# A change to a kernel

A Trainium2 kernel in raw Bass. Each change is traced through the code before it is run; then its result is given, and at the end why.

## The inputs

From the reference program:

~~~python
kernel_name = 'mk_prb_d1_jaxref_r8_3d9be5'
~~~

The reference program's inputs, by name, type and shape:

~~~text
L0_attn_x: float32 [16, 256, 128]
L0_attn_Wq: float32 [8, 8]
L0_attn_Wk: float32 [8, 8]
L0_attn_Wv: float32 [8, 8]
L0_ffn_gate_w: float32 [128, 16]
L0_ffn_gate_b: float32 [16]
L0_ffn_w1: float32 [16, 128, 176]
L0_ffn_b1: float32 [16, 176]
L0_ffn_w3: float32 [16, 128, 176]
L0_ffn_b3: float32 [16, 176]
L0_ffn_w2: float32 [16, 176, 128]
L0_ffn_b2: float32 [16, 128]
L0_ffn_sw1: float32 [128, 352]
L0_ffn_sb1: float32 [352]
L0_ffn_sw3: float32 [128, 352]
L0_ffn_sb3: float32 [352]
L0_ffn_sw2: float32 [352, 128]
L0_ffn_sb2: float32 [128]
~~~

## The kernel

This version passes the check below. Parts that the changes do not touch are left out, as marked.

~~~python
import concourse.bass as bass
from concourse import mybir
from contextlib import ExitStack
ALU = mybir.AluOpType
ACT = mybir.ActivationFunctionType
AX = mybir.AxisListType
F32 = mybir.dt.float32
F32R = mybir.dt.float32r
BF16 = mybir.dt.bfloat16
I32 = mybir.dt.int32
U32 = mybir.dt.uint32
P = 128
C, T = 16, 256
N = C * T
NT = N // P
GT = 4
NG = NT // GT
GW = GT * P
QT = 2 * GT
POOLED = (4, 5)
HT = NT // 2
H, D = 16, 8
NE, F = 16, 176
FH = F // 2
FP = 96
SP3 = 112
F2 = 2 * F
SF = 352
# ... lines 29 to 35 stand in the diff
UP_BANK = (0, 2)
X_BANK, AT_BANK, DN_BANK = (2, 5), (7, 4), 6
ROW = P + 16
TOK, CWT = P + 1, P + 2
RS = N // P + 1
ND = NS - 2 * N // P
NSL = NE * RS + ND
NZ = NE + ND
CL, NC = 2, NT // 2
YX = 8
DONE = (HT, HT + 8, HT + 12, HT + 14, NT)
LV = len(DONE) + 1
TAIL = tuple((c, 2) for c in range(0, C - 2, 2)) + ((C - 2, 1), (C - 1, 1))
# ... lines 49 to 69 stand in the diff
WQ = NE * F2 // NW
NBIAS = NE * F2
K_ID, K_BLK, K_U, K_ONE = 0, 128, 256, 384
K_REV = 512
K_SLOT = K_REV + NE
K_EOFF = K_SLOT + 1
# ... lines 76 to 83 stand in the diff
K_SB = K_GB + NE
K_HL = K_SB + 2 * NB
K_FIN = K_HL + NE
K_FINB = K_FIN + UN
KW = K_FINB + UN
WARM = 9
NY = 2 * N + NZ * P
class Chain:
    def __init__(self, eng, sem):
        self.eng, self.sem, self.base, self.n = eng, sem, 0, 0
    def did(self, ins):
        ins.then_inc(self.sem, 1)
        self.n += 1
    def sync(self, ins=None):
        if ins is not None:
            self.did(ins)
        self.eng.wait_ge(self.sem, self.base + self.n)
# ... lines 101 to 104 left out
def build(nc, d):
    ctx = ExitStack()
    with ctx:
        def sb(name, shape, dt=F32):
            return ctx.enter_context(nc.sbuf_tensor(name, shape, dt))
        def sem(name):
            return ctx.enter_context(nc.semaphore(name))
        xslot = nc.dram_tensor("xslot", (NSL * P, ROW), F32).ap()
# ... lines 113 to 118 stand in the diff
        X = sb("X", [P, NT, P])
        XR = sb("XR", [P, NT, ROW])
        xnT = sb("xnT", [P, N])
# ... lines 122 to 127 left out
        fzb = sb("fzb", [P, NZ * ROW])
        fz = fzb[:]
        xsum = sb("xsum", [P, C])
# ... lines 131 to 135 left out
        gw, gb = kc[:, K_GW:K_GW + NE], kc[0:1, K_GB:K_GB + NE]
        sbc = kc[:, K_SB:K_SB + 2 * NB].rearrange("p (c k) -> p c k", k=2)
        fw = sb("fw", [P, NE * (F2 + 2 * P)])
# ... lines 139 to 144 stand in the diff
        w13l = sb("w13l", [P, NE * F2], F32R)
        rxh = sb("rxh", [P, 4, P], F32R)
        rxl = sb("rxl", [P, 4, P], F32R)
# ... lines 148 to 153 stand in the diff
        gate = sb("gate", [P, 8, NT * NE])
        lg, ex, lg2, m1, m2, eq = (gate[:, k].rearrange("p (t e) -> p t e", e=NE) for k in range(6))
        keep = gate[:, 7, 0:NE * HT].rearrange("p (e t) -> p e t", t=HT)
        Vb = gate[:, 0:4].rearrange("p k w -> p (k w)").rearrange("p (c e) -> p c e", c=C)
        sm = sb("sm", [P, 8, NT])
        se = gate[:, 6, 0:3 * LV * NE].rearrange("p (k w) -> p k w", k=3)
        mxa = sb("mxa", [P, 2 * H])
# ... lines 161 to 167 left out
        fin = sb("fin", [1, len(FINAL) * UN], I32)
        finf = sb("finf", [1, len(FINAL) * UN])
        sS = sb("sS", [P, 2, NB, GW])
        sG = w13l[:].bitcast(F32)[:, 0:2 * NB * GW].rearrange("p (b c w) -> p b c w", b=2, c=NB)
        vS = sb("vS", [C, P])
        def landing(c, w):
            flat, n = (XR[:].rearrange("p t r -> p (t r)"), c) if c < YX else (xnT, c - YX)
            return flat[:, n * 2 * CL * P:(n + w) * 2 * CL * P].rearrange("p (t k e) -> p t k e", k=2, e=P)
# ... lines 176 to 186 stand in the diff
        rev_b = kc[:, K_REV:K_REV + NE].rearrange("p (a e) -> p a e", a=1).to_broadcast([P, HT, NE])
# ... lines 188 to 194 stand in the diff
        s_var, s_std, s_rs, s_xn, s_xp, s_tp, s_xt = (sem(n) for n in ("s_var", "s_std", "s_rs", "s_xn", "s_xp", "s_tp", "s_xt"))
        s_gl, s_y, s_pr, s_m2 = (sem(n) for n in ("s_gl", "s_y", "s_pr", "s_m2"))
        s_lg, s_dl, s_ds, s_exg, s_exa, s_v, s_vs = (sem(n) for n in ("s_lg", "s_dl", "s_ds", "s_exg", "s_exa", "s_v", "s_vs"))
        s_cum, s_tot, s_rk, s_em, s_idx, s_cw, s_pad, s_sl, s_slt = (
            sem(n) for n in ("s_cum", "s_tot", "s_rk", "s_em", "s_idx", "s_cw", "s_pad", "s_sl", "s_slt"))
        s_up, s_sg, s_si, s_sm, s_z, s_za = (sem(n) for n in ("s_up", "s_sg", "s_si", "s_sm", "s_z", "s_za"))
        s_at, s_ax = sem("s_at"), sem("s_ax")
        k_s1, k_r1 = (sem(n) for n in ("k_s1", "k_r1"))
        d_sc = [[[sem(f"d_sc{k}{h}{q}") for q in range(2)] for h in range(2)] for k in range(2)]
        d_rx = [sem(f"d_rx{u}") for u in range(UN)]
        d_y = [sem(f"d_y{u}") for u in range(UN)]
        r_tp, r_xh, r_xl, r_up, r_sg, r_a, r_at, r_att, r_dn, r_y = (
            sem(n) for n in ("r_tp", "r_xh", "r_xl", "r_up", "r_sg", "r_a", "r_at", "r_att", "r_dn", "r_y"))
        d_yl = [sem(f"d_yl{i}") for i in range(len(TAIL))]
        d_o = sem("d_o")
# ... lines 210 to 216 stand in the diff
        y_v = ydram[0:2 * N, :].rearrange("(p t k) e -> p t k e", t=NT, k=2)
        xs_v = xslot.rearrange("(s p) r -> s p r", p=P)
        def steps(run, between={}):
# ... lines 220 to 231 left out
        block = ctx.enter_context(nc.Block(no_gpsimd_drain=True))
        @block.sync
        def _(sp):
# ... lines 235 to 242 stand in the diff
            for g in range(4, NG):
                load_x(g)
            sp.dma_start(wbd[:].rearrange("p a b -> p (a b)"), d["wqk"]).then_inc(l_ws, 16)
# ... lines 246 to 255 stand in the diff
                sp.dma_start(bdram[k].rearrange("(p w) -> p w", p=P), part[:].bitcast(F32)).then_inc(d_bst, 16)
            sp.wait_ge(s_vs, 1)
            sp.dma_start(vdram.rearrange("a (c e) -> (a c) e", c=C), vS[:]).then_inc(d_vs, 16)
            pad = sp.alloc_register("pad")
            sp.wait_ge(s_pad, 1)
            for e in range(NE):
                sp.reg_load(pad, padr[0:1, e:e + 1])
                row = sp.snap(pad, min_val=e * RS * P, max_val=e * RS * P + N)
# ... lines 264 to 267 left out
            sp.dma_start(Vb.rearrange("p c e -> p (c e)"), vdram.to_broadcast([P, C * P])).then_inc(d_vb, 16)
            sp.wait_ge(d_bst, 32)
            sp.wait_ge(d_fill, 16 + 16 * NE)
            sp.dma_start(w13h[WP:P, :].bitcast(F32), bdram[0:1, :]).then_inc(d_bup, 16)
            sp.wait_ge(s_sm, 2 * NB)
            sp.dma_start(w13l[WP:P, :].bitcast(F32), bdram[1:2, :]).then_inc(d_bup, 16)
# ... lines 274 to 277 left out
            held = [sp.alloc_register(f"slot{v}") for v in range(HELD)]
            def load(j, u, used):
                at = slice(j, j + 1) if isinstance(j, int) else bass.ds(j, 1)
                sp.reg_load(held[u % HELD], emi[1:2, at])
                if used is not None:
# ... lines 283 to 289 stand in the diff
                load(u, u, None)
            sp.wait_ge(s_fin, 1)
            last = {}
            for n, i in enumerate(FINAL):
                last[i] = {}
                for j in range(NS - UN, COVER[FINAL[i] - 1]):
                    k = n * UN + j - (NS - UN)
                    last[i][j] = sp.value_load(fin[0:1, k:k + 1], min_val=16 * (j // UN), max_val=16 * (j // UN + 1))
            scattered(1)
            def fetch(i):
                c, w = TAIL[i]
                sp.dma_start(landing(c, w), y_v[:, c * CL:(c + w) * CL, :, :]).then_inc(d_yl[i], 16)
# ... lines 302 to 312 stand in the diff
            def store_added(i):
                c, w = TAIL[i]
                sp.wait_ge(s_l2, 2 * LOOP_ADDS.index(i) + 2)
                sp.dma_start(out_v[:, c:c + w, :],
                             X[:, c * CL:(c + w) * CL, :].rearrange("p (c b) e -> p c (b e)", b=CL)).then_inc(d_o, 16)
            landed(6)
            fetch(6)
            landed(7)
            fetch(7)
            landed(8)
            fetch(8)
            for i in LOOP_ADDS:
                store_added(i)
            for i in (7, 8):
                c, w = TAIL[i]
                sp.wait_ge(s_f2, TAIL_DVE.index(i) + 1)
                sp.dma_start(out_v[:, c:c + w, :],
                             X[:, c * CL:(c + w) * CL, :].rearrange("p (c b) e -> p c (b e)", b=CL)).then_inc(d_o, 16)
            for j in range(NS - UN, NS):
                sp.wait_ge(d_y[j % UN], 16 * (j // UN + 1))
            sp.wait_ge(d_o, 16 * len(TAIL))
        @block.gpsimd
        def _(pool):
# ... lines 336 to 338 left out
            ch.sync(pool.memset(keep, 1.0))
            pool.memset(keep[:, :, 0:1], 0.0).then_inc(k_keep, 1)
# ... lines 341 to 346 stand in the diff
            pool.tensor_copy(obf[:], kc[:, K_ONE:K_ONE + P]).then_inc(k_bf, 1)
            pool.wait_ge(k_fz, 1)
            pool.tensor_copy(fz.rearrange("p (s r) -> p s r", r=ROW)[:, :, TOK:TOK + 1].bitcast(I32),
                             kc[:, K_PAD:K_PAD + NZ].bitcast(I32).rearrange("p (s a) -> p s a", a=1)).then_inc(k_fz, 1)
            ch.did(pool.tensor_copy(XR[:, :, TOK:TOK + 1].bitcast(I32),
                                    kc[:, K_TOK:K_TOK + NT].bitcast(I32).rearrange("p (s a) -> p s a", a=1)))
            ch.did(pool.tensor_copy(alt[:, :, 0:1].bitcast(I32),
                                    kc[:, K_TOK2:K_TOK2 + NT].bitcast(I32).rearrange("p (s a) -> p s a", a=1)))
            pool.wait_ge(l_ws, 16)
            pool.tensor_tensor(wbd[:], wbd[:], kc[:, K_BLK:K_BLK + P].rearrange("p (a b) -> p a b", a=1)
                               .to_broadcast([P, 3, P]), ALU.mult).then_inc(k_wbd, 1)
            for g in POOLED:
                pool.wait_ge(s_rs, g // 2 + 1)
                for t in range(g * GT, (g + 1) * GT):
# ... lines 361 to 366 stand in the diff
                for k in range(2):
                    pool.wait_ge(s_idx, 2 * h + k + 1)
                    pool.wait_ge(s_cw, 2 * h + k + 1)
                    for q in range(2):
                        part = slice(h * HT + q * QT, h * HT + (q + 1) * QT)
# ... lines 372 to 374 left out
                        for t in range(part.start, part.stop):
                            if n in PACE_UP:
# ... lines 377 to 384 stand in the diff
                                                    XR[:, t, :], None).then_inc(d_sc[k][h][q], 16)
                            n += 1
            for p in range(NP):
                pool.wait_ge(r_y, p + 1)
                for j in range(2 * p, 2 * p + width(p)):
                    v = j % UN
                    gate()
                    pool.indirect_dma_start(ydram, bass.IndirectOffsetOnAxis(ap=RX[:, v, TOK:TOK + 1].bitcast(I32), axis=0),
                                            yb[:, v, :], None).then_inc(d_y[v], 16)
        @block.vector
        def _(dve):
            ch = Chain(dve, cd)
            def stats(g):
                dve.wait_ge(l_x[g], 16)
                for t in range(g * GT, (g + 1) * GT):
                    ins = dve.bn_stats(st[:, t, :], X[:, t, :])
                ch.sync(ins)
                for t in range(g * GT, (g + 1) * GT):
                    ins = dve.bn_aggr(mv[:, t, :], st[:, t, :])
                ins.then_inc(s_var, 1)
# ... lines 405 to 408 left out
            def norm(g):
                dve.wait_ge(s_rs, g // 2 + 1)
                for t in range(g * GT, (g + 1) * GT):
                    ins = dve.tensor_scalar(XR[:, t, 0:P], X[:, t, :], mv[:, t, 0:1], rstd[:, t:t + 1],
                                            ALU.subtract, ALU.mult)
                ins.then_inc(s_xn, 1)
            def half(h):
                return slice(h * HT, (h + 1) * HT)
            def flat(v, h):
                return v[:, half(h)].rearrange("p t e -> p (t e)")
            def first(h):
                v = half(h)
                at = PS[:, G_BANK[h], 0:HT * NE].rearrange("p (t e) -> p t e", e=NE)
                dve.wait_ge(s_gl, (h + 1) * NG // 2)
                ch.sync(dve.tensor_reduce(sm[:, MX, v], at, AX.X, ALU.max))
                dve.tensor_tensor(lg[:, v], at, over_e(sm[:, MX, v]), ALU.subtract).then_inc(s_dl, 1)
# ... lines 425 to 431 left out
            def second(h):
                v = half(h)
                dve.tensor_reduce(sm[:, MX2, v], lg2[:, v], AX.X, ALU.max).then_inc(s_m2, 1)
# ... lines 435 to 443 left out
            def weigh(h):
# ... lines 445 to 449 left out
                dve.tensor_tensor(alt[:, v, 1:2], sm[:, CW2, v].rearrange("p (t a) -> p t a", a=1),
                                  XR[:, v, CWT:CWT + 1], ALU.mult).then_inc(s_cw, 1)
            def rank(h):
                dve.wait_ge(k_keep, 1)
                dve.tensor_tensor_scan(cum[:, h].rearrange("p e t -> p (e t)"), keep.rearrange("p e t -> p (e t)"),
                                       mbf[:, h].rearrange("p e t -> p (e t)"), 0.0, ALU.mult, ALU.add).then_inc(s_cum, 1)
            def index(k, h):
# ... lines 457 to 463 left out
                dve.tensor_reduce(idx[:, k, v], eq[:, v], AX.X, ALU.max).then_inc(s_idx, 1)
            dve.memset(eps[:], EPS).then_inc(k_warm, 1)
            dve.memset(prod[:, 0, 0:2 * P], 1.0).then_inc(k_warm, 1)
            dve.memset(sS[96:128, :, 2, :], 1.0).then_inc(k_s1, 1)
# ... lines 468 to 493 left out
            dve.tensor_tensor(blo[:], braw[:], bhi[:].bitcast(F32), ALU.subtract).then_inc(k_bl, 1)
            def slot_table():
                level, ends, left = (se[:, k, :] for k in range(3))
                lv, lf, size = (v.rearrange("p (k e) -> p k e", e=NE) for v in (level, left, sz[:]))
                slot_no = kc[0:NS, K_SLOT:K_SLOT + 1]
                dve.wait_ge(s_tot, 1)
                dve.tensor_tensor(padr[:], PS[0:1, 4, (LV - 1) * NE:LV * NE], kc[0:1, K_EOFF:K_EOFF + NE], ALU.add).then_inc(s_pad, 1)
                ch.sync(dve.tensor_tensor(ntl[:], PS[:, 4, 0:LV * NE], kc[:, K_RND:K_RND + LV * NE], ALU.add))
# ... lines 502 to 504 left out
                ch.did(dve.tensor_tensor(size[:, 1:LV, :], lv[:, 1:LV, :], lv[:, 0:LV - 1, :], ALU.subtract))
                ch.sync(dve.tensor_scalar(left, level, -1.0, float(RS), ALU.mult, ALU.add))
                ch.did(dve.tensor_tensor(lf[:, 1:LV, 0:NE - 1], lf[:, 1:LV, 0:NE - 1], lv[:, 0:LV - 1, 1:NE], ALU.add))
                ch.did(dve.scalar_tensor_tensor(out=lf[:, 0:LV - 1, NE - 1], in0=lv[:, 0:LV - 1, 0], scalar=-float(NE * RS),
                                                in1=lf[:, 0:LV - 1, NE - 1], op0=ALU.add, op1=ALU.add))
                ch.sync(dve.tensor_tensor_scan(ends, kc[:, K_ONE:K_ONE + LV * NE], sz[:], 0.0, ALU.mult, ALU.add))
                ch.sync(dve.tensor_tensor(ge[:, 2, :], slot_no.to_broadcast([NS, LV * NE]), ends[0:NS], ALU.is_ge))
                ch.did(dve.tensor_tensor(ge[:, 0, :], ge[:, 2, :], kc[0:NS, K_STEP:K_STEP + LV * NE], ALU.mult))
                ch.sync(dve.tensor_tensor(ge[:, 1, :], ge[:, 2, :], left[0:NS], ALU.mult))
                ch.sync(dve.tensor_reduce(slf[:], ge[:, 0:2, :], AX.X, ALU.add))
                ch.sync(dve.tensor_scalar(slf[:, 0:1], slf[:, 0:1], float(NE - 1), None, ALU.min))
                dve.tensor_tensor(slf[:, 1:2], slf[:, 1:2], slot_no, ALU.add).then_inc(s_sl, 1)
            def final_waits():
                reach = se[0:1, 1, :].rearrange("p (k e) -> p k e", e=NE)[:, LV - len(FINAL):LV, NE - 1:NE].to_broadcast([1, len(FINAL), UN])
                at = kc[0:1, K_FIN:K_FIN + UN].rearrange("p (a j) -> p a j", a=1).to_broadcast([1, len(FINAL), UN])
                base = kc[0:1, K_FINB:K_FINB + UN].rearrange("p (a j) -> p a j", a=1).to_broadcast([1, len(FINAL), UN])
                ch.sync(dve.tensor_tensor(finf[:].rearrange("p (k j) -> p k j", j=UN), reach, at, ALU.is_gt))
                dve.scalar_tensor_tensor(out=fin[:].rearrange("p (k j) -> p k j", j=UN),
                                         in0=finf[:].rearrange("p (k j) -> p k j", j=UN), scalar=16.0, in1=base,
                                         op0=ALU.mult, op1=ALU.add).then_inc(s_fin, 1)
# ... lines 525 to 527 left out
            def gated(g, b):
                for c, (_, m) in enumerate(SCH):
                    dve.wait_ge(s_si, g * NB + c + 1)
                    dve.tensor_tensor(sS[0:m, b, c, :], sS[0:m, b, c, :], sG[0:m, b, c, :], ALU.mult).then_inc(s_sm, 1)
            def gated_up(g, c):
                m, k, b = SCH[c][1], (c + g) % 2, g % 2
                dve.wait_ge(s_sg, g * NB + c + 2 * NB + 1)
                dve.scalar_tensor_tensor(out=sS[0:m, b, c, :], in0=PS[0:m, 2 + k, :], scalar=sbc[0:m, c, 1:2],
                                         in1=sS[0:m, b, c, :], op0=ALU.add, op1=ALU.mult).then_inc(s_sm, 1)
            def add_z(g):
# ... lines 538 to 558 stand in the diff
                    ch.sync()
                dve.tensor_tensor(prod[:, g % 2, :].rearrange("p (t e) -> p t e", t=GT),
                                  PS[:, 6 + g % 2, :].rearrange("p (t e) -> p t e", t=GT),
                                  XR[:, g * GT:(g + 1) * GT, 0:P], ALU.mult).then_inc(s_pr, 1)
            def tally(g):
                dve.wait_ge(s_pr, g + 1)
                ch.did(dve.tensor_reduce(sc[:, g * GT * H:(g + 1) * GT * H],
                                         prod[:, g % 2, :].rearrange("p (r d) -> p r d", d=D), AX.X, ALU.add))
# ... lines 567 to 573 stand in the diff
                ch.sync(dve.tensor_reduce(mxa[:], sc_v.rearrange("p c r -> p r c"), AX.X, ALU.max))
                dve.tensor_tensor(sd[:], sc_v, mxa[:].rearrange("p (a r) -> p a r", a=1).to_broadcast([P, C, 2 * H]),
                                  ALU.subtract).then_inc(s_ds, 1)
            def shares():
# ... lines 578 to 584 stand in the diff
            first(1)
            add_z(0)
# ... lines 587 to 589 left out
            gated_up(2, 0)
            third(1)
            gated_up(2, 1)
# ... lines 593 to 598 left out
            gated_up(2, 2)
            split(0)
            gated_up(3, 0)
            score(1)
            tally(1)
            gated_up(3, 1)
            split(1)
            score(2)
            slot_table()
            gated_up(3, 2)
            split(2)
# ... lines 610 to 616 left out
            split(3)
            add_z(2)
            gated_up(4, 0)
            gated_up(4, 1)
# ... lines 621 to 623 left out
            gated_up(4, 2)
# ... lines 625 to 628 left out
            split(4)
            add_z(3)
            shares()
            gated_up(5, 0)
# ... lines 633 to 660 stand in the diff
                    dve.wait_ge(r_xh, p + 2)
                    dve.tensor_tensor(rxl[:, q:q + w, :].rearrange("p b e -> p (b e)"), x_bank(p + 1),
                                      rxh[:, q:q + w, :].rearrange("p b e -> p (b e)").bitcast(F32), ALU.subtract).then_inc(r_xl, 1)
                if has(p):
                    q, w = 2 * (p % 2), width(p)
                    dve.wait_ge(r_sg, p + 1)
                    dve.tensor_tensor(ra[:, q:q + w, :], sg[:, q:q + w, :], ups(p, F, F2), ALU.mult).then_inc(r_a, 1)
                if has(p - 2):
                    w, v = width(p - 2), 2 * (p - 2) % UN
                    dve.wait_ge(r_dn, p - 1)
# ... lines 671 to 677 stand in the diff
                c, w = TAIL[i]
                o = X[:, (c + b) * CL:(c + b + 1) * CL, :]
                rows = landing(c, w)[:, b * CL:(b + 1) * CL, k, :]
# ... lines 681 to 684 left out
                dve.tensor_tensor(o, rows, o, ALU.add).then_inc(s_l2 if k else s_l1, 1)
            for p in range(-1, NP + 2):
                if p == 0:
                    dense_six()
# ... lines 689 to 694 stand in the diff
            for n, i in enumerate(TAIL_DVE):
                c, w = TAIL[i]
                o = X[:, c * CL:(c + w) * CL, :]
                dve.wait_ge(d_yl[i], 16)
                dve.tensor_tensor(o, landing(c, w)[:, :, 0, :], o, ALU.add).then_inc(s_f1, 1)
                dve.wait_ge(s_f1, n + 1)
                dve.tensor_tensor(o, o, landing(c, w)[:, :, 1, :], ALU.add).then_inc(s_f2, 1)
        @block.scalar
        def _(act):
            def early(n):
# ... lines 705 to 707 left out
                act.activation(sS[0:m, g, c, :], PS[0:m, EARLY[n % 2][0], :], ACT.Identity, bias=sbc[0:m, c, 0:1]).then_inc(s_sg, 1)
                act.activation(sG[0:m, g, c, :], PS[0:m, EARLY[n % 2][1], :], ACT.Identity, bias=sbc[0:m, c, 1:2]).then_inc(s_sg, 1)
            def silus(g):
                for c, (_, m) in enumerate(SCH):
                    act.wait_ge(s_sg, 2 * (g * NB + c) + 2)
                    act.activation(sS[0:m, g, c, :], sS[0:m, g, c, :], ACT.Silu).then_inc(s_si, 1)
            def shifted_exp(h):
                act.wait_ge(s_dl, h + 1)
                v = slice(h * HT, (h + 1) * HT)
# ... lines 717 to 721 left out
            def copies(g):
                act.wait_ge(s_tp, g + 1)
                for k in range(2):
                    act.activation(xnT[:, g * GW + k * T:g * GW + (k + 1) * T], PS[:, g % 2, k * T:(k + 1) * T],
                                   ACT.Copy, accum_out=xsum[:, 2 * g + k:2 * g + k + 1]).then_inc(s_xt, 1)
# ... lines 727 to 729 left out
            def gates(g, c):
                m, b = SCH[c][1], g % 2
                k = (c + g) % 2
# ... lines 733 to 740 stand in the diff
            act.wait_ge(l_kc, 16)
            copies(0)
# ... lines 743 to 757 left out
            act.wait_ge(l_b, 16)
            act.activation(bhi[:], braw[:], ACT.Copy).then_inc(k_bh, 1)
# ... lines 760 to 764 left out
            act.activation(mbd[:], PS[:, 0, 0:P], ACT.Copy).then_inc(k_mbd, 1)
            act.wait_ge(s_v, 1)
            act.activation(vS[:], PS[0:C, 1, 0:P], ACT.Copy).then_inc(s_vs, 1)
# ... lines 768 to 808 left out
            def run(p):
                if has(p + 1):
                    q, w = 2 * ((p + 1) % 2), width(p + 1)
                    act.wait_ge(r_tp, p + 2)
                    act.activation(rxh[:, q:q + w, :].rearrange("p b e -> p (b e)"), x_bank(p + 1),
                                   ACT.Copy).then_inc(r_xh, 1)
                if has(p):
                    q, w = 2 * (p % 2), width(p)
                    act.wait_ge(r_up, p + 1)
                    act.activation(sg[:, q:q + w, :], ups(p, 0, F), ACT.Silu).then_inc(r_sg, 1)
                if has(p - 1):
                    b, w = (p - 1) % 2, width(p - 1)
                    act.wait_ge(r_at, p)
                    act.activation(raT[0:FH, b, 0:2 * w * P], PS[0:FH, AT_BANK[b], 0:2 * w * P], ACT.Copy).then_inc(r_att, 1)
# ... lines 823 to 826 left out
            act.activation(X[:, c * CL:(c + w) * CL, :].rearrange("p t e -> p (t e)"), PS[:, 0, :], ACT.Copy).then_inc(r_fs, 1)
            act.wait_ge(r_fs, 1)
            act.dma_start(out_v[:, c:c + w, :],
                          X[:, c * CL:(c + w) * CL, :].rearrange("p (c b) e -> p c (b e)", b=CL)).then_inc(d_o, 16)
            c, w = TAIL[TAIL_DVE[0]]
            act.wait_ge(s_f2, 1)
            act.dma_start(out_v[:, c:c + w, :],
                          X[:, c * CL:(c + w) * CL, :].rearrange("p (c b) e -> p c (b e)", b=CL)).then_inc(d_o, 16)
        @block.tensor
        def _(pe):
            def turn(g):
# ... lines 838 to 843 left out
                for t in range(GT):
                    ins = pe.transpose(PS[:, g % 2, t * P:(t + 1) * P], XR[:, g * GT + t, 0:P], ident)
                ins.then_inc(s_tp, 1)
            def bias(h):
                pe.matmul(PS[:, G_BANK[h], 0:HT * NE].rearrange("p (t e) -> p t e", e=NE), kc[0:1, K_ONE:K_ONE + P],
                          gb.rearrange("p (a e) -> p a e", a=1).to_broadcast([1, HT, NE]), start=True, stop=False)
            def logits(g):
                pe.wait_ge(s_xt, 2 * g + 2)
                for t in range(g * GT, (g + 1) * GT):
                    k = t % HT
                    ins = pe.matmul(PS[:, G_BANK[t // HT], k * NE:(k + 1) * NE], xnT[:, t * P:(t + 1) * P], gw, start=False, stop=(k == HT - 1))
                ins.then_inc(s_gl, 1)
            def rank(h):
# ... lines 857 to 860 left out
                pe.matmul(at, obf[0:2, :], eob[:].rearrange("p (e a) -> p e a", a=1).to_broadcast([2, NE, HT]), start=False, stop=False)
                if h:
                    pe.matmul(at, obf[:], cum[:, 0, :, HT - 1:HT].to_broadcast([P, NE, HT]), start=False, stop=False)
                pe.matmul(at, obf[:], cum[:, h], start=False, stop=True).then_inc(s_rk, 1)
            def project(g):
                if g >= 2:
                    pe.wait_ge(s_pr, g - 1)
                for t in range(GT):
                    tile = g * GT + t
                    ins = pe.matmul(PS[:, 6 + g % 2, t * P:(t + 1) * P], xnT[:, tile * P:(tile + 1) * P], mbd[:],
                                    start=True, stop=True)
                ins.then_inc(s_y, 1)
            def up(g, c):
# ... lines 874 to 877 left out
                else:
                    pe.wait_ge(s_sm, g * NB + c - 1)
# ... lines 880 to 893 stand in the diff
                    pe.wait_ge(s_sg, 2 * n - 2)
                xv = xnT[:, (n // NB) * GW:(n // NB + 1) * GW]
                pe.matmul(PS[0:m, EARLY[n % 2][0], :], sw1[:, f:f + m], xv, start=True, stop=True)
                pe.matmul(PS[0:m, EARLY[n % 2][1], :], sw3[:, f:f + m], xv, start=True, stop=True).then_inc(s_up, 1)
            def down(g):
# ... lines 899 to 902 left out
                elif g:
                    pe.wait_ge(s_za, g)
                for t in range(GT):
                    zt = PS[:, 5 if g < 2 else 4, t * P:(t + 1) * P]
                    for c, (_, m) in enumerate(SCH):
                        k = m + (c == NB - 1)
                        ins = pe.matmul(zt, sS[0:k, b, c, t * P:(t + 1) * P], sw2[0:k, c, :], start=(c == 0), stop=(c == NB - 1))
                ins.then_inc(s_z, 1)
# ... lines 911 to 913 left out
            pe.wait_ge(l_kc, 16)
# ... lines 915 to 919 left out
            pe.wait_ge(l_sw, 16)
# ... lines 921 to 941 left out
            pe.wait_ge(s_xt, 2 * NG)
            pe.matmul(PS[:, 0, 0:P], wbd[:, 0, :], wbd[:, 1, :], start=True, stop=True).then_inc(k_mbd, 1)
            pe.matmul(PS[0:C, 1, 0:P], xsum[:], wbd[:, 2, :], start=True, stop=True).then_inc(s_v, 1)
            pe.wait_ge(s_sg, 4 * NB)
            pe.wait_ge(k_s1, 1)
            pe.wait_ge(l_s2, 32)
# ... lines 948 to 954 left out
            pe.wait_ge(s_dl, 2)
            project(1)
# ... lines 957 to 963 stand in the diff
                ins = pe.matmul(at, obf[:], cum[:, 0, :, HT - 1], start=True, stop=(k < 2))
                if k >= 2:
                    ins = pe.matmul(at, obf[:], cum[:, 1, :, DONE[k - 1] - HT - 1], start=False, stop=True)
# ... lines 967 to 1012 stand in the diff
                        pe.wait_ge(r_xl, p + 1)
                    if p == 0:
                        pe.wait_ge(s_wl, NW)
                    for i in range(width(p + 1)):
                        j = 2 * (p + 1) + i
                        pe.wait_ge(d_rx[j % UN], 16 * (j // UN + 1))
                        ins = pe.transpose(x_bank(p + 1)[:, i * P:(i + 1) * P], RX[:, j % UN, 1:P + 1], ident)
                    ins.then_inc(r_tp, 1)
                if has(p):
                    q = 2 * (p % 2)
                    if p == 0:
                        pe.wait_ge(s_sm, NG * NB)
                        pe.wait_ge(d_bup, 32)
                        pe.wait_ge(l_w2, 16)
                    if not has(p + 1):
                        pe.wait_ge(r_xl, p + 1)
                    for i in range(width(p)):
                        e = expert(2 * p + i)
                        for k, (x, w) in enumerate(((rxh, w13h), (rxl, w13h), (rxh, w13l))):
                            ins = pe.matmul(PS[:, UP_BANK[p % 2] + i, 0:F2], x[:, q + i, :], w[:, bass.ds(e * F2, F2)],
                                            start=(k == 0), stop=(k == 2))
                    ins.then_inc(r_up, 1)
                    if has(p + 1):
                        for i in range(width(p + 1)):
                            read_expert(2 * (p + 1) + i)
                if has(p - 1):
# ... lines 1039 to 1045 stand in the diff
                        for k in range(2):
                            ins = pe.transpose(PS[0:FH, AT_BANK[b], (2 * i + k) * P:(2 * i + k + 1) * P],
                                               ra[:, q + i, k * FH:(k + 1) * FH], ident)
                    ins.then_inc(r_at, 1)
                if has(p - 2):
                    b = p % 2
                    pe.wait_ge(r_att, p - 1)
# ... lines 1053 to 1059 stand in the diff
                                            w2[0:n, bass.ds(e * 2 * P + k * P, P)], start=(k == 0), stop=(k == 1))
                    ins.then_inc(r_dn, 1)
            for j in range(width(0)):
# ... lines 1063 to 1068 left out
            pe.matmul(at, ident, X[:, c * CL:(c + w) * CL, :], start=True, stop=False)
            pe.matmul(at, ident, landing(c, w)[:, :, 0, :], start=False, stop=False)
            pe.matmul(at, ident, landing(c, w)[:, :, 1, :], start=False, stop=True).then_inc(r_f, 1)
def constants():
    import numpy as np
    k = np.zeros((P, KW), np.float32)
    i, j = np.arange(P)[:, None], np.arange(P)[None, :]
    k[:, K_ID:K_ID + P] = i == j
    k[:, K_BLK:K_BLK + P] = i // D == j // D
    k[:, K_U:K_U + P] = -1.0 * (i >= j)
    k[:, K_ONE:K_ONE + P] = 1
    k[:, K_REV:K_REV + NE] = NE - np.arange(NE)
    k[:, K_SLOT] = np.arange(P)
    k[:, K_EOFF:K_EOFF + NE] = np.arange(NE) * (RS * P)
    kb = k.view(np.int32)
    kb[:, K_TOK:K_TOK + NT] = (i * NT + np.arange(NT)[None, :]) * 2
    kb[:, K_TOK2:K_TOK2 + NT] = kb[:, K_TOK:K_TOK + NT] + 1
    kb[:, K_PAD:K_PAD + NZ] = 2 * N + np.arange(NZ)[None, :] * P + i
    k[:, K_RND + NE:K_RND + LV * NE] = P - 1
    k[:, K_STEP:K_STEP + LV * NE] = 1
    k[0, K_HL:K_HL + NE] = np.arange(NE) * (RS // 32 * 32 * P)
    k[1, K_HL:K_HL + NE] = np.arange(NE) * (RS % 32 * P)
# ... lines 1091 to 1099 stand in the diff
    a = {n: np.asarray(v) for n, v in inp.items()}
    f = "L0_ffn_"
    w13 = np.concatenate([a[f + "w1"], a[f + "w3"]], axis=2)
    b13 = np.concatenate([a[f + "b1"], a[f + "b3"]], axis=1)
    w2 = np.zeros((FP, NE, 2, P), np.float32)
    w2[0:FH] = a[f + "w2"].reshape(NE, 2, FH, P).transpose(2, 0, 1, 3)
    w2[FH, :, 0] = a[f + "b2"]
    kc = constants()
    kc[:, K_GW:K_GW + NE] = a[f + "gate_w"]
    kc[:, K_GB:K_GB + NE] = a[f + "gate_b"]
    for c, (at, m) in enumerate(SCH):
        for k, n in enumerate(("sb1", "sb3")):
            v = a[f + n][at:at + m]
            kc[0:len(v), K_SB + 2 * c + k] = v
    sw2 = np.zeros((256 + SP3, P), np.float32)
    sw2[0:SF] = a[f + "sw2"]
    sw2[SF] = a[f + "sb2"]
    r = {
        "x": a["L0_attn_x"].reshape(N, P),
        "kc": kc,
        "wqk": np.concatenate([np.tile(a["L0_attn_Wq"], (H, H)), np.tile(a["L0_attn_Wk"], (H, H)),
# ... lines 1121 to 1127 stand in the diff
def program(nc, arrays):
    d = {n: nc.dram_tensor(f"in_{n}", v.shape, mybir.dt.from_np(v.dtype), kind="ExternalInput").ap()
         for n, v in arrays.items()}
    d["out"] = nc.dram_tensor("out_0", (N, P), F32, kind="ExternalOutput").ap()
    build(nc, d)
def kernel(**inputs):
# ... lines 1134 to 1139 left out
    return r.results[0]["out_0"].reshape(C, T, P)
~~~

## The check

Each version is built for the chip and then run in the instruction-level simulator with its race detector on. The run must end, and the outputs must be finite and agree with the reference within bounds. A version can fail by a data race, a semaphore race, a deadlock, NaN or inf, wrong values, a read of memory that it has not written, or a refusal by the build. The simulator fills memory that was never written with NaN and refuses most reads of bytes that still belong to an earlier tile. The race detector takes semaphore waits and drains, with what follows from them, as order. Queue order serves between TensorE's matmuls and transposes, except in the row-tile case below; on another engine it does not order a compute instruction's write after an earlier compute instruction's read, whatever the distance. It also counts as data races, when nothing orders them, two engines on one PSUM bank and 32-partition quadrant, reads included; two matmuls from different row tiles of one tiling mode into one bank and quadrant; and two Pool instructions in which different Q7 cores both read or both write the same 16 partitions, the cores being counted from each operand's start partition. A wait on an engine's compute instruction covers its earlier compute instructions. Most reads of SBUF or PSUM bytes last written under another tensor's name are refused, padding included.

## Change 1, to the kernel above

~~~diff
--- before.py
+++ after.py
@@ -29,7 +29,7 @@
 SCH = [(0, 128), (128, 128), (256, 96)]
 NB = len(SCH)
 NS = (2 * N + NE * (P - 1)) // P
-UN = 12
+UN = 16
 HELD = 4
 EHELD = 8
 NP = (NS + 1) // 2
@@ -49,21 +49,20 @@
 LOOP_ADDS = (0, 1, 2, 3, 4)
 TAIL_PE = 5
 TAIL_DVE = (6, 7, 8)
-ADD_AT = (58, 59, 61, 62, 64, 65, 67, 68, 70, 71, 73, 74, 76, 77, 79, 80, 81, 81, 82, 82)
+ADD_AT = (60, 61, 63, 64, 66, 67, 69, 70, 72, 73, 75, 76, 78, 79, 81, 81, 82, 82, 83, 83)
 COVER = tuple((2 * t * P + NE * (P - 1)) // P for t in DONE)
-FETCH = {59: 0, 61: 1, 63: 2, 65: 3, 74: 4, 76: 5}
+FETCH = {63: (0,), 65: (1,), 67: (2,), 69: (3,), 78: (4, 5)}
 FINAL = {6: 3, 7: 4, 8: 5}
-LOOPED = 60
+LOOPED = 64
+CFRONT = 8
 NW = 11
-KEPT = 4
-RAW = 9
+KEPT = 5
 WP = P - 1
 EARLY = ((2, 3), (5, 6))
 EG = 7
 G_BANK = (4, 7)
 PACE_UP = {0: 4, 1: 5, 4: 6, 14: 8, 18: 9, 20: 10, 23: 11, 25: 12, 27: 13, 42: 16, 43: 17, 48: 18, 49: 19, 54: 20, 56: 21, 58: 22, 59: 23, 62: 24}
 PACE_Y = {12: 1, 17: 2, 22: 3, 28: 4, 29: 5, 34: 6, 35: 7, 37: 8}
-PACE_W = {21: 1, 24: 2, 26: 3, 31: 4, 40: 5, 44: 6, 50: 7, 53: 8, 57: 9, 60: 10}
 PACE_Z = {10: 1, 16: 2, 39: 4, 46: 5, 52: 6}
 EPS = 1e-5
 BIG = 3.0e38
@@ -76,8 +75,7 @@
 K_TOK = K_EOFF + NE
 K_TOK2 = K_TOK + NT
 K_PAD = K_TOK2 + NT
-K_FOLD = K_PAD + NZ
-K_RND = K_FOLD + P
+K_RND = K_PAD + NZ
 K_STEP = K_RND + LV * NE
 K_GW = K_STEP + LV * NE
 K_GB = K_GW + NE
@@ -113,6 +111,7 @@
         ydram = nc.dram_tensor("ydram", (NY, P), F32).ap()
         vdram = nc.dram_tensor("vdram", (1, C * P), F32).ap()
         bdram = nc.dram_tensor("bdram", (2, NBIAS), F32).ap()
+        wdram = nc.dram_tensor("wdram", (1, NBIAS), F32).ap()
         kc = sb("kc", [P, KW])
         lbf = sb("lbf", [P, P], BF16)
         obf = sb("obf", [P, P], BF16)
@@ -139,6 +138,7 @@
         w13 = fw[:, 0:NE * F2]
         w2 = fw[0:FP, NE * F2:NE * (F2 + 2 * P)]
         braw = sb("braw", [P, NBIAS // P])
+        wneg = sb("wneg", [P, NBIAS // P])
         bhi = sb("bhi", [P, NBIAS // P], F32R)
         blo = sb("blo", [P, NBIAS // P], F32R)
         w13h = sb("w13h", [P, NE * F2], F32R)
@@ -148,6 +148,7 @@
         sc = sb("sc", [P, NT * H])
         sd = sb("sd", [P, C, 2 * H])
         pr = sc[:].rearrange("p (c r) -> p c r", c=C)
+        ap = sd[:].rearrange("p (k c) r -> p k (c r)", k=2)
         alt = sb("alt", [P, NT, 2])
         mbf = sb("mbf", [P, 2, NE, HT], BF16)
         cum = sb("cum", [P, 2, NE, HT], BF16)
@@ -176,11 +177,10 @@
         RX = fw[:, 0:UN * ROW].rearrange("p (u r) -> p u r", r=ROW)
         prod_w = prod[:].rearrange("p b w -> p (b w)")
         sg = prod_w[:, 2 * P:2 * P + 4 * F].rearrange("p (b w) -> p b w", b=4)
+        ra = sS[:, 0].rearrange("p c w -> p (c w)")[:, 0:4 * F].rearrange("p (b w) -> p b w", b=4)
         Wk = fw[:, UN * ROW:UN * ROW + (UN + 8) * P]
         yb = Wk[:, 0:UN * P].rearrange("p (u e) -> p u e", e=P)
         raT = Wk[0:FH + 1, UN * P:(UN + 8) * P].rearrange("p (b w) -> p b w", b=2)
-        A_AT = UN * ROW + (UN + 8) * P
-        ra = fw[:, A_AT:A_AT + 4 * F].rearrange("p (b w) -> p b w", b=4)
         PS = ctx.enter_context(nc.psum_tensor("PS", [P, 8, 512], F32))
         MX, MX2, R1, R2, SUM, CW1, CW2 = range(7)
         ident = kc[:, K_ID:K_ID + P]
@@ -188,7 +188,7 @@
         def over_e(col):
             return col.rearrange("p (t a) -> p t a", a=1).to_broadcast([P, HT, NE])
         l_x = [sem(f"l_x{g}") for g in range(NG)]
-        l_kc, l_ws, l_sw, l_s2, l_w13, l_w2, l_b = (sem(n) for n in ("l_kc", "l_ws", "l_sw", "l_s2", "l_w13", "l_w2", "l_b"))
+        l_kc, l_ws, l_sw, l_s2, l_w2, l_b = (sem(n) for n in ("l_kc", "l_ws", "l_sw", "l_s2", "l_w2", "l_b"))
         cd, ca, cp = sem("cd"), sem("ca"), sem("cp")
         k_fz, k_bf, k_wbd, k_mbd, k_bh, k_bl, k_keep, k_warm = (sem(n) for n in ("k_fz", "k_bf", "k_wbd", "k_mbd", "k_bh", "k_bl", "k_keep", "k_warm"))
         d_bst, d_bup, d_fill, d_vs, d_vb = (sem(n) for n in ("d_bst", "d_bup", "d_fill", "d_vs", "d_vb"))
@@ -210,7 +210,8 @@
         r_f, r_fs = sem("r_f"), sem("r_fs")
         s_fin, s_l1, s_l2 = sem("s_fin"), sem("s_l1"), sem("s_l2")
         p_gate = sem("p_gate")
-        s_w, s_wh, s_wl = sem("s_w"), sem("s_wh"), sem("s_wl")
+        s_wh, s_wl = sem("s_wh"), sem("s_wl")
+        l_wn, k_wn, d_wn, d_wb, d_wa = (sem(n) for n in ("l_wn", "k_wn", "d_wn", "d_wb", "d_wa"))
         s_f1, s_f2 = sem("s_f1"), sem("s_f2")
         x_v = d["x"].rearrange("(c p b) e -> p c (b e)", p=P, b=CL)
         out_v = d["out"].rearrange("(c p b) e -> p c (b e)", p=P, b=CL)
@@ -235,8 +236,10 @@
             def load_x(g):
                 sp.dma_start(X[:, g * GT:(g + 1) * GT, :].rearrange("p (c b) e -> p c (b e)", b=CL),
                              x_v[:, g * GT // CL:(g + 1) * GT // CL, :]).then_inc(l_x[g], 16)
-            for g in range(3):
+            for g in range(2):
                 load_x(g)
+            sp.dma_start(wneg[:], d["w13"][WP:P, :].rearrange("a (p w) -> (a p) w", p=P)).then_inc(l_wn, 16)
+            load_x(2)
             sp.dma_start(kc[:], d["kc"]).then_inc(l_kc, 16)
             load_x(3)
             sp.dma_start(sw13[:], d["sw13"]).then_inc(l_sw, 16)
@@ -246,10 +249,13 @@
             sp.dma_start(sw2[:, 0:2, :], d["sw2"][0:256, :].rearrange("(c p) n -> p c n", p=P)).then_inc(l_s2, 16)
             sp.dma_start(sw2[0:SP3, 2, :], d["sw2"][256:256 + SP3, :]).then_inc(l_s2, 16)
             sp.dma_start(braw[:], d["biases"]).then_inc(l_b, 16)
+            sp.wait_ge(k_wn, 1)
+            sp.dma_start(wdram.rearrange("a (p w) -> (a p) w", p=P), wneg[:]).then_inc(d_wn, 16)
             sp.wait_ge(k_fz, 2)
             fz_v = fz.rearrange("p (q r) -> p q r", r=ROW)
             sp.dma_start(xs_v[NE * RS:NSL].rearrange("s p r -> p s r"), fz_v[:, NE:NZ, :]).then_inc(d_fill, 16)
-            sp.dma_start(w13, d["w13"]).then_inc(l_w13, 16)
+            sp.wait_ge(d_wn, 16)
+            sp.dma_start(w13, wdram.to_broadcast([P, NBIAS])).then_inc(d_wb, 16)
             sp.dma_start(w2, d["w2"]).then_inc(l_w2, 16)
             sp.wait_ge(k_bl, 1)
             for k, part in enumerate((bhi, blo)):
@@ -283,7 +289,8 @@
                     sp.wait_ge(d_y[u], 16 * used)
                 sl = sp.snap(held[u % HELD], min_val=0, max_val=NSL - 1)
                 sp.dma_start(RX[:, u, :], xs_v[bass.ds(sl, 1)].rearrange("s p r -> p (s r)")).then_inc(d_rx[u], 16)
-            sp.wait_ge(s_w, KEPT)
+            sp.wait_ge(s_wh, KEPT)
+            sp.wait_ge(s_wl, KEPT)
             sp.wait_ge(s_em, 1)
             scattered(0)
             for u in range(UN):
@@ -302,11 +309,12 @@
             with sp.Fori(1, LOOPED // UN) as it:
                 for u in range(UN):
                     load(it * UN + u, u, it)
-            fetch(FETCH[LOOPED - 1])
+            for i in FETCH[LOOPED - 1]:
+                fetch(i)
             for j in range(LOOPED, NS):
                 load(j, j % UN, j // UN)
-                if j in FETCH:
-                    fetch(FETCH[j])
+                for i in FETCH.get(j, ()):
+                    fetch(i)
             def landed(i):
                 for j in range(NS - UN, COVER[FINAL[i] - 1]):
                     sp.wait_ge(d_y[j % UN], last[i][j])
@@ -341,6 +349,8 @@
             pool.memset(fz, 0.0).then_inc(k_fz, 1)
             pool.memset(XR[:, :, CWT + 1:ROW], 0.0)
             pool.memset(XR[:, :, P:P + 1], 1.0)
+            pool.wait_ge(l_wn, 16)
+            pool.tensor_scalar(wneg[:], wneg[:], -1.0, None, ALU.mult).then_inc(k_wn, 1)
             pool.wait_ge(l_kc, 16)
             pool.tensor_copy(lbf[:], kc[:, K_U:K_U + P])
             pool.tensor_copy(eob[:], kc[0:2, K_HL:K_HL + NE])
@@ -361,6 +371,8 @@
                     ins = pool.tensor_scalar(XR[:, t, 0:P], X[:, t, :], mv[:, t, 0:1], rstd[:, t:t + 1],
                                              ALU.subtract, ALU.mult)
                 ins.then_inc(s_xp, 1)
+            pool.wait_ge(d_wb, 16)
+            pool.dma_start(w13, d["w13"], accum_op=ALU.add, max_dma_last_dim=NBIAS).then_inc(d_wa, 16)
             ch.sync()
             n = 0
             for h in range(2):
@@ -377,8 +389,6 @@
                                 pool.wait_ge(s_up, PACE_UP[n])
                             if n in PACE_Y:
                                 pool.wait_ge(s_y, PACE_Y[n])
-                            if n in PACE_W:
-                                pool.wait_ge(s_w, PACE_W[n])
                             if n in PACE_Z:
                                 pool.wait_ge(s_z, PACE_Z[n])
                             pool.indirect_dma_start(xslot, bass.IndirectOffsetOnAxis(ap=idx[:, k, t:t + 1], axis=0),
@@ -538,21 +548,31 @@
                 dve.wait_ge(s_z, g + 1)
                 v = X[:, g * GT:(g + 1) * GT, :].rearrange("p t e -> p (t e)")
                 dve.tensor_tensor(v, PS[:, 5 if g < 2 else 4, :], v, ALU.add).then_inc(s_za, 1)
-            def attend(g, z_in):
-                for k in range(2):
-                    c = g * 2 + k
-                    prv = PS[:, 6, c * 2 * H:(c + 1) * 2 * H].rearrange("p (b h) -> p b h", b=2).rearrange(
-                        "p b (h a) -> p b h a", a=1).to_broadcast([P, 2, H, D])
-                    vbv = Vb[:, c:c + 1, :].rearrange("p a (h e) -> p a h e", h=H).to_broadcast([P, 2, H, D])
-                    ins = dve.tensor_tensor(PS[:, 7, k * 2 * P:(k + 1) * 2 * P].rearrange("p (b h e) -> p b h e", b=2, h=H),
-                                            prv, vbv, ALU.mult)
-                ins.then_inc(s_at, 1)
-                dve.wait_ge(s_at, g + 1)
-                if z_in:
-                    dve.wait_ge(s_za, g + 1)
+            def attend_product(g, k):
+                c = g * 2 + k
+                prv = pr[:, c, :].rearrange("p (b h) -> p b h", b=2).rearrange(
+                    "p b (h a) -> p b h a", a=1).to_broadcast([P, 2, H, D])
+                vbv = Vb[:, c:c + 1, :].rearrange("p a (h e) -> p a h e", h=H).to_broadcast([P, 2, H, D])
+                return dve.tensor_tensor(ap[:, k, :].rearrange("p (b h e) -> p b h e", b=2, h=H), prv, vbv, ALU.mult)
+            def attend(g):
+                attend_product(g, 0)
+                attend_product(g, 1).then_inc(s_at, 2)
+                dve.wait_ge(s_at, 2 * g + 2)
+                dve.wait_ge(s_za, g + 1)
                 v = X[:, g * GT:(g + 1) * GT, :].rearrange("p t e -> p (t e)")
-                dve.tensor_tensor(v, PS[:, 7, :], v, ALU.add).then_inc(s_ax, 1)
-                dve.wait_ge(s_ax, g + 1)
+                dve.tensor_tensor(v, ap[:].rearrange("p k w -> p (k w)"), v, ALU.add).then_inc(s_ax, 2)
+                dve.wait_ge(s_ax, 2 * g + 2)
+            def attend_late(n):
+                c = CFRONT + n // 2
+                if n % 2 == 0:
+                    if c >= CFRONT + 2:
+                        dve.wait_ge(s_ax, c - 1)
+                    attend_product(c // 2, c % 2).then_inc(s_at, 1)
+                else:
+                    dve.wait_ge(s_at, c + 1)
+                    dve.wait_ge(s_za, c // 2 + 1)
+                    v = X[:, c * CL:(c + 1) * CL, :].rearrange("p t e -> p (t e)")
+                    dve.tensor_tensor(v, ap[:, c % 2, :], v, ALU.add).then_inc(s_ax, 1)
             def score(g):
                 dve.wait_ge(s_y, g + 1)
                 if g >= 2:
@@ -567,7 +587,7 @@
             def split(q):
                 dve.wait_ge(s_wh, q + 1)
                 cols = slice(q * WQ, (q + 1) * WQ)
-                dve.tensor_tensor(w13l[0:WP, cols], PS[0:WP, 5, 0:WQ], w13h[0:WP, cols].bitcast(F32), ALU.subtract).then_inc(s_wl, 1)
+                dve.tensor_tensor(w13l[0:WP, cols], w13[0:WP, cols], w13h[0:WP, cols].bitcast(F32), ALU.subtract).then_inc(s_wl, 1)
             def shift_scores():
                 ch.sync()
                 sc_v = sc[:].rearrange("p (c r) -> p c r", c=C)
@@ -578,7 +598,7 @@
                 dve.wait_ge(s_exa, 1)
                 ch.sync(dve.tensor_reduce(mxa[:], pr.rearrange("p c r -> p r c"), AX.X, ALU.add))
                 ch.sync(dve.reciprocal(mxa[:], mxa[:]))
-                ch.sync(dve.tensor_tensor(PS[:, 6, :].rearrange("p (c r) -> p c r", c=C), pr,
+                ch.sync(dve.tensor_tensor(pr, pr,
                                           mxa[:].rearrange("p (a r) -> p a r", a=1).to_broadcast([P, C, 2 * H]), ALU.mult))
                 dve.wait_ge(d_vb, 16)
             gated(0, 0)
@@ -633,28 +653,25 @@
             gated_up(5, 1)
             split(5)
             add_z(4)
-            attend(0, True)
+            attend(0)
             gated_up(5, 2)
-            attend(1, True)
+            attend(1)
             split(6)
             gated_up(6, 0)
-            attend(2, True)
-            attend(3, True)
+            attend(2)
+            attend(3)
             split(7)
             gated_up(6, 1)
-            attend(4, True)
             gated_up(6, 2)
             split(8)
             add_z(5)
             gated_up(7, 0)
-            attend(5, True)
             gated_up(7, 1)
             split(9)
-            dve.wait_ge(s_w, RAW)
+            gated_up(7, 2)
+            split(10)
+            dve.wait_ge(s_wl, NW)
             dve.memset(Wk[64:96, UN * P:(UN + 8) * P], 1.0).then_inc(k_r1, 1)
-            gated_up(7, 2)
-            attend(6, False)
-            split(10)
             def run(p):
                 if has(p + 1):
                     q, w = 2 * ((p + 1) % 2), width(p + 1)
@@ -671,7 +688,6 @@
                     dve.tensor_tensor(yb[:, v:v + w, :], PS[:, DN_BANK, 0:w * P].rearrange("p (b e) -> p b e", e=P),
                                       RX[:, v:v + w, CWT:CWT + 1].to_broadcast([P, w, P]), ALU.mult).then_inc(r_y, 1)
             def dense_six():
-                attend(7, False)
                 add_z(6)
             def add_rows(n):
                 i, b, k = LOOP_ADDS[n // 4], n // 2 % 2, n % 2
@@ -689,6 +705,9 @@
                 if p == 1:
                     add_z(7)
                 run(p)
+                if 2 <= p < 2 + C - CFRONT:
+                    attend_late(2 * p - 4)
+                    attend_late(2 * p - 3)
                 for n, at in enumerate(ADD_AT):
                     if at // 2 == p:
                         add_rows(n)
@@ -733,8 +752,10 @@
                 act.wait_ge(s_up, g * NB + c + 1)
                 act.activation(sS[0:m, b, c, :], PS[0:m, k, :], ACT.Silu, bias=sbc[0:m, c, 0:1]).then_inc(s_sg, 1)
             def high(q):
-                act.wait_ge(s_w, q + 1)
-                act.activation(w13h[0:WP, q * WQ:(q + 1) * WQ], PS[0:WP, 5, 0:WQ], ACT.Copy).then_inc(s_wh, 1)
+                if q == 0:
+                    act.wait_ge(d_wa, 16)
+                cols = slice(q * WQ, (q + 1) * WQ)
+                act.activation(w13h[0:WP, cols], w13[0:WP, cols], ACT.Copy).then_inc(s_wh, 1)
             act.wait_ge(k_warm, 1)
             act.activation(eps[:, 1:2], eps[:, 0:1], ACT.Sqrt)
             deviation(0)
@@ -880,14 +901,6 @@
                 xv = xnT[:, g * GW:(g + 1) * GW]
                 pe.matmul(PS[0:m, k, :], sw1[:, f:f + m], xv, start=True, stop=True)
                 pe.matmul(PS[0:m, 2 + k, :], sw3[:, f:f + m], xv, start=True, stop=True).then_inc(s_up, 1)
-            def fold(q):
-                if q:
-                    pe.wait_ge(s_wl, q)
-                else:
-                    pe.wait_ge(l_w13, 16)
-                    pe.wait_ge(s_za, 2)
-                pe.matmul(PS[:, 5, 0:WQ], kc[:, K_FOLD:K_FOLD + P], w13[:, q * WQ:(q + 1) * WQ],
-                          start=True, stop=True).then_inc(s_w, 1)
             def early(n):
                 f, m = SCH[n % NB]
                 if n >= 2:
@@ -957,7 +970,6 @@
             up(2, 2)
             rank(1)
             up(3, 0)
-            fold(0)
             pe.wait_ge(s_idx, 4)
             for k in range(LV):
                 at = PS[:, 4, k * NE:(k + 1) * NE]
@@ -967,46 +979,38 @@
             ins.then_inc(s_tot, 1)
             project(2)
             up(3, 1)
-            fold(1)
             up(3, 2)
-            fold(2)
             up(4, 0)
             project(3)
             pe.wait_ge(s_sl, 1)
             pe.matmul(PS[0:2, 4, LV * NE:LV * NE + NS], slf[:], ident[0:NS, 0:NS], start=True, stop=True).then_inc(s_slt, 1)
             project(4)
             up(4, 1)
-            fold(3)
             down(2)
             project(5)
             project(6)
             up(4, 2)
             project(7)
             down(3)
-            fold(4)
             up(5, 0)
             up(5, 1)
-            fold(5)
             down(4)
             up(5, 2)
             up(6, 0)
-            fold(6)
             down(5)
-            fold(7)
             up(6, 1)
             up(6, 2)
-            fold(8)
             up(7, 0)
             up(7, 1)
-            fold(9)
             up(7, 2)
-            fold(10)
             pe.wait_ge(s_sm, NG * NB - 1)
             held = [pe.alloc_register(f"expert{v}") for v in range(EHELD)]
             def read_expert(j):
                 pe.reg_load(held[j % EHELD], emi[0:1, j:j + 1])
+            value = {}
             def expert(j):
-                return pe.snap(held[j % EHELD], min_val=0, max_val=NE - 1)
+                value[j] = pe.snap(held[j % EHELD], min_val=0, max_val=NE - 1)
+                return value[j]
             def run(p):
                 if has(p + 1):
                     if has(p):
@@ -1039,7 +1043,7 @@
                     q, b = 2 * ((p - 1) % 2), (p - 1) % 2
                     pe.wait_ge(r_a, p)
                     if p == 1:
-                        pe.wait_ge(s_ax, NG)
+                        pe.wait_ge(s_pr, NG)
                     if p == 2:
                         pe.wait_ge(s_za, NG)
                     for i in range(width(p - 1)):
@@ -1053,7 +1057,7 @@
                     if p > 2:
                         pe.wait_ge(r_y, p - 2)
                     for i in range(width(p - 2)):
-                        e = expert(2 * (p - 2) + i)
+                        e = value.pop(2 * (p - 2) + i)
                         for k in range(2):
                             n = FH + 1 - k
                             ins = pe.matmul(PS[:, DN_BANK, i * P:(i + 1) * P], raT[0:n, b, (2 * i + k) * P:(2 * i + k + 1) * P],
@@ -1091,9 +1095,6 @@
     k[:, K_STEP + NE - 1:K_STEP + (LV - 1) * NE:NE] = 1 - NE
     k[0, K_FIN:K_FIN + UN] = np.arange(NS - UN, NS)
     k[0, K_FINB:K_FINB + UN] = np.arange(NS - UN, NS) // UN * 16
-    kf = k[:, K_FOLD:K_FOLD + P]
-    kf[np.arange(1, P), np.arange(P - 1)] = 1
-    kf[0, 0:P - 1] = -1
     return k
 def arrays_of(inp):
     import numpy as np
@@ -1121,7 +1122,7 @@
                                np.tile(a["L0_attn_Wv"].T, (H, H))], axis=1),
         "biases": b13.reshape(P, NBIAS // P),
         "sw13": np.concatenate([a[f + "sw1"], a[f + "sw3"]], axis=1), "sw2": sw2,
-        "w13": w13.transpose(1, 0, 2).reshape(P, NE * F2),
+        "w13": np.roll(w13.transpose(1, 0, 2).reshape(P, NE * F2), -1, axis=0),
         "w2": w2.reshape(FP, NE * 2 * P),
     }
     return {n: np.ascontiguousarray(v) for n, v in r.items()}
~~~

### Trace

1. Diff, in order.
- Constants: UN 12→16, with ADD_AT, FETCH, LOOPED, KEPT, CFRONT; PACE_W and K_FOLD go.
- New DRAM `wdram`, new SBUF `wneg` [128,44]; `ap` is a view of `sd`; `ra` moves from `fw` into `sS[:,0]`.
- Semaphores: l_w13 and s_w go; l_wn, k_wn, d_wn, d_wb, d_wa come.
- SP: loads `wneg`, stores it to `wdram`, broadcasts it to `w13`; RX loads wait on s_wh and s_wl; fetch tuples.
- Pool: negates `wneg`, issues the accumulating DMA, loses the PACE_W waits.
- DVE: attention product in SBUF, half of it late; `split` reads `w13`; the memset of Wk moves.
- ACT: `high` reads `w13`. PE: folds go, s_ax wait becomes s_pr, expert values are kept. Host: `w13` rolled, fold matrix gone.

2. Fold arithmetic. Old row m was w13[m+1]-w13[0] for m<127. `np.roll(..., -1, axis=0)` puts old row m+1 at m and old row 0 at 127. `wneg` is minus row 127, laid out 128×44 = 5632, and broadcast to every partition. Adding the rolled matrix gives the same difference. Row 127 becomes 0 and is not read (`w13[0:WP]`). Values agree.

3. Order of that chain. SP loads (l_wn), Pool waits 16 and multiplies in place (k_wn), SP stores (d_wn 16), SP waits and broadcasts (d_wb), Pool waits 16 and accumulates (d_wa), `high(0)` waits d_wa. Each DMA waits for the full count of the one before, as the Trainium skill demands of an accumulating DMA beside other accesses. Accumulate from the Pool queue is the legal queue. The skill gives a 2048-element CCE maximum; the rows of `w13` are 5632 elements long, and the call passes `max_dma_last_dim=NBIAS`. What the builder does with that parameter is not shown, so no failure follows from it.

4. Can this chain deadlock? SP before d_wb waits only k_wn, k_fz 2 and d_wn. Pool gives k_wn and k_fz before its d_wb wait; POOLED needs s_rs from early statistics. The scatters come after. No cycle.

5. Space in `fw`: RX 16·144 = 2304; yb ends at 4352; raT ends at 5376, below w2 at 5632. With WQ = 512, KEPT = 5 frees 2560 ≥ 2304 columns. RX loads wait s_wh 5 and s_wl 5, so both readers are done there. yb and raT columns need all pieces: `dve.wait_ge(s_wl, NW)` precedes the memset and all run() writes, and ACT writes raT only after r_at, downstream of it.

6. `ra` in `sS`: 704 columns of parity 0, chunks 0 and part of 1; the ones rows sit in chunk 2. Does down(6), which reads parity 0, finish before the first `ra` write? At p=0 DVE runs dense_six, where add_z(6) waits s_z 7, before run(0). Down(7) reads parity 1. Same tensor name, so no foreign bytes.

7. Removed fold waits. Was split(0), writing w13l over sG, ordered after DVE's gated reads only through fold(0)? Now gated_up(2,2) comes earlier on DVE and waits s_sg 15, which follows gates(2,2), s_up 9 and up(2,2), which waits s_sm 7 in the printed else branch. That exceeds the six gated increments. Bank 5: its last users are early work and down(0), down(1), read by add_z; x transposes there come in run(0), whose s_wl NW wait covers DVE's earlier reads. Some guards of down and up stand in left-out lines.

8. PE p==1: bank 7 is now last read by score, and s_pr 8 covers scores 6 and 7, hence banks 6 and 7. The down bank 6 at p=2 follows. Bank 4 keeps its s_za NG wait.

9. Attention. `ap` is [128,2,256]; `sd` was last read by the exp, covered by s_exa. `pr` scaled in place after a synced reduce. attend(0..3): product pair gives s_at 2,4,6,8; the add waits s_at and s_za and gives s_ax 2..8, waited each time. Late: p=2 does c=8: s_at 9, wait 9, s_za 5, s_ax 9. c=10 waits s_ax 9 before rewriting half 0. p=9 does c=15: waits s_ax 14, s_at 16, s_za 8; add_z(7) ran at p=1. Increments of 2 on a DVE instruction differ from the skill's "compute semaphores by 1", while its Bass usage only shows 1 as possible; later thresholds are consistent with 2.

10. Who needs the late X? The adds for c=14, 15 are not waited on directly by DVE. Their tail additions wait d_yl[7], d_yl[8]; those fetches wait d_y, which follow late r_y increments of DVE, covering p=9. The PE tail for c=10 follows r_a waits far beyond p=5. Ordered.

11. Fetch counts. NS = 79, COVER = 47, 63, 71, 75, 79. Loop trips j=16..63; load 63 waits slot 47, so slots 0..46 are scattered: fetch 0 is right. Load 78 waits slot 62: fetches 4, 5 need 0..62, exact. FINAL: j=63 uses base 48, j=64..78 base 64, the preceding count of each slot. Sixteen distinct slots.

12. ADD_AT's last value 83 gives p=41 = NP+1, the last trip. add_rows(0) at p=30 needs slot 47, written by r_y in run(25). Piece 4 at p=41 needs slot 62, run(33). No stall.

13. Registers. SP holds 8+12+16 = 36 values across its loop, formerly 24. The register limit is not stated by the Trainium skill; open risk. On PE a kept value for pair p is used at run(p+2); its `held` register is rewritten at run(p+3), so even an alias is right.

14. Forecast: no race, cycle or wrong value was found. The riskiest new access is the accumulation into `w13`, closed by `pool.wait_ge(d_wb, 16)` and `act.wait_ge(d_wa, 16)`. The remaining risk is a build refusal over registers, the long accumulate, or the increments of 2. A pass is expected.

Verdict before the run: it passes the check (chance of passing: 77 in 100).

### Result

The version passed the check. It also gave the right result on a Trainium2 chip.

## Why change 1 passed

A near version failed with a data race:

~~~text
RaceCondition: Single-core race (core 0)
WRITE(fw) without proper synchronization with prior op READ(fw) which is DVE instruction #227, but this WRITE is only synchronized with DVE instructions through #225.
Prior Instruction I-2164 : DVE TensorTensor wait:S[s_wh]>=10 out=[dt.float32r@w13l_set+4608:[[5632, 127], [1, 512]]] in=[dt.float32@fw_set+4608:[[9728, 127], [1, 512]], dt.float32@w13h_set+4608:[[5632, 127], [1, 512]]] op=AluOpType.subtract  update:S[s_wl]++1
Current Instruction I-2169 : DVE Memset out=[dt.float32@fw_set+626944:[[9728, 32], [1, 1024]]] mode=Const constant=1065353216  update:S[k_r1]++1
~~~

From that version to this one:

~~~diff
--- before.py
+++ after.py
@@ -671,4 +671,5 @@
             gated_up(7, 2)
             split(10)
+            dve.wait_ge(s_wl, NW)
             dve.memset(Wk[64:96, UN * P:(UN + 8) * P], 1.0).then_inc(k_r1, 1)
             def run(p):
@@ -1007,6 +1008,8 @@
             def read_expert(j):
                 pe.reg_load(held[j % EHELD], emi[0:1, j:j + 1])
+            value = {}
             def expert(j):
-                return pe.snap(held[j % EHELD], min_val=0, max_val=NE - 1)
+                value[j] = pe.snap(held[j % EHELD], min_val=0, max_val=NE - 1)
+                return value[j]
             def run(p):
                 if has(p + 1):
@@ -1055,5 +1058,5 @@
                         pe.wait_ge(r_y, p - 2)
                     for i in range(width(p - 2)):
-                        e = expert(2 * (p - 2) + i)
+                        e = value.pop(2 * (p - 2) + i)
                         for k in range(2):
                             n = FH + 1 - k
~~~

The place most easily broken is `dve.memset(Wk[64:96, UN * P:(UN + 8) * P], 1.0)`. With UN = 16 it writes `fw` columns 4352 to 5375 on partitions 64 to 95. After this change `split` itself reads `w13[0:WP, cols]` on DVE: pieces 8, 9 and 10 cover columns 4096 to 5631, so all three overlap the memset.

The near version went from `split(10)` straight to the memset. Its message names the pair: the prior read waits `S[s_wh]>=10` at offset 4608, which is `split(9)`, and the write starts at 626944 = 64·9728 + 4352. The write was ordered with DVE instructions only through #225, and the read was #227.

The deciding rule is in the stated check, and the message applies it: queue order on DVE does not order a write after an earlier read. `dve.wait_ge(s_wl, NW)` closes it, since all 11 `split` increments must arrive first. ACT's reads are covered too, because each `split` waits for `s_wh`.

In the kernel before the change, PE's `fold` read these bytes, and `split` read PSUM. There `dve.wait_ge(s_w, RAW)` with RAW = 9 covered `fold(8)`, and the memset's columns 3264 to 4287 ended inside that piece.

The trace in hindsight. The forecast was right. Step 5 decided it: it placed raT up to column 5376 and noted that `dve.wait_ge(s_wl, NW)` precedes the memset. Step 14 chose the accumulation into `w13` as the riskiest access, while the near failure lay at the memset that step 5 had closed. The result settles for this version the doubts left open in steps 3, 9 and 13: the long accumulate, the increments of 2, and the 36 values held on SP (24 before) all built, and the kernel gave the right result on the chip. Step 7 left some guards of `down` and `up` to lines left out.

To carry over. When a change moves the reading of a buffer from one engine to the engine that later overwrites it, check that a wait or an explicit drain orders the overwrite after those reads, for every piece that overlaps its columns.
